# A change to a kernel

A Trainium2 kernel in raw Bass. Each change is traced through the code before it is run; then its result is given, and at the end why.

## The inputs

The reference program's inputs, by name, type and shape:

~~~text
L0_attn_a_x: float32 [1, 1024, 512]
L0_attn_a_wq_a: float32 [128, 512]
L0_attn_a_q_a_ln_w: float32 [128]
L0_attn_a_wq_b: float32 [4096, 128]
L0_attn_a_wkv_a: float32 [96, 512]
L0_attn_a_kv_a_ln_w: float32 [32]
L0_attn_a_wkv_b: float32 [6144, 32]
L0_attn_a_wo: float32 [512, 4096]
L0_attn_b_W_in: float32 [2048, 512]
L0_attn_b_conv_w: float32 [1024, 4]
L0_attn_b_conv_b: float32 [1024]
L0_attn_b_W_x: float32 [64, 1024]
L0_attn_b_W_dt: float32 [1024, 32]
L0_attn_b_b_dt: float32 [1024]
L0_attn_b_A_log: float32 [1024, 16]
L0_attn_b_D: float32 [1024]
L0_attn_b_W_out: float32 [512, 1024]
L0_ffn_W_gate: float32 [1376, 512]
L0_ffn_W_up: float32 [1376, 512]
L0_ffn_W_down: float32 [512, 1376]
~~~

## The kernel

This version passes the check below. Parts that the changes do not touch are left out, as marked.

~~~python
import math
from contextlib import ExitStack
import numpy as np
import concourse.bass as bass
from concourse import mybir
F32 = mybir.dt.float32
F32R = mybir.dt.float32r
BF16 = mybir.dt.bfloat16
ALU = mybir.AluOpType
ACT = mybir.ActivationFunctionType
AX_X = mybir.AxisListType.X
P = 128
S, DM = 1024, 512
NT = S // P
DC = DM // P
H, NOPE, ROPE, VD = 32, 64, 64, 128
QR, KVR = 128, 32
HG = 4
NG = H // HG
QW = ROPE + KVR
QK = QW + 1
SOFTMAX_SCALE = (NOPE + ROPE) ** -0.5 * (0.1 * math.log(128.0) + 1.0) ** 2
# ... lines 23 to 47 left out
        self.sem, self.base = handle, base
    def __call__(self, value):
        return self.sem, self.base + value
def layer(nc, x, wq_a, q_ln, wq_b, wkv_a, kv_ln, wkv_b, wo, w_in, conv_w, conv_b, w_x, w_dt, b_dt,
          a_log, d_skip, w_out, w_gate, w_up, w_down, rope_cos, rope_sin, out):
    top = ExitStack()
    def sb_in(stack, name, shape, dt=F32):
        return stack.enter_context(nc.sbuf_tensor(name, shape, dt))
    def sem(name):
        return top.enter_context(nc.semaphore(name))
    with top:
        bank = [top.enter_context(nc.psum_tensor(f"bank{i}", [P, 512], F32)) for i in range(8)]
        X = sb_in(top, "X", [P, NT, DM])
        XnT = sb_in(top, "XnT", [P, DC, S])
        ident = sb_in(top, "ident", [P, P])
        identb = sb_in(top, "identb", [P, P], BF16)
        ones = sb_in(top, "ones", [P, KVR])
# ... lines 65 to 79 left out
        def layer_norm(tag, load=None):
# ... lines 81 to 86 left out
            with nc.Block() as block:
                @block.vector
                def _(dve):
# ... lines 90 to 97 left out
                    for t in range(NT):
                        dve.tensor_scalar(Xn[:, t, :], X[:, t, :], meanvar[:, t, 0:1], rstd[:, t:t + 1],
                                          ALU.subtract, ALU.mult).then_inc(xn_done.sem, 1)
                @block.gpsimd
                def _(pool):
                    if load is not None:
                        pool.memset(neghalf[:], -0.5).then_inc(const_step, 1)
                        pool.memset(ident[:], 0.0).then_inc(const_step, 1)
                        pool.memset(ones[:], 1.0).then_inc(consts, 1)
# ... lines 107 to 110 left out
                        pool.tensor_copy(identb[:], ident[:]).then_inc(consts, 1)
                    pool.wait_ge(*aggr_done(NT))
                    pool.tensor_scalar(veps[:, 0:NT], meanvar[:, :, 1], 1e-5, None, ALU.add).then_inc(eps_done.sem, 1)
# ... lines 114 to 116 left out
                def _(pe):
# ... lines 118 to 126 left out
                def _(act):
# ... lines 128 to 132 left out
                def _(sp):
# ... lines 134 to 137 left out
        WQ = sb_in(att, "WQ", [P, H * QW])
        WVO = sb_in(att, "WVO", [P, NG, DM])
        QnT = sb_in(att, "QnT", [P, S])
        KTM = sb_in(att, "KTM", [P, NT, QK])
        KTh = sb_in(att, "KTh", [QK, S], F32R)
        KTl = sb_in(att, "KTl", [QK, S], F32R)
        cosT = sb_in(att, "cosT", [P, NT, 2, 32])
        sinT = sb_in(att, "sinT", [P, NT, 2, 32])
        maskqk = sb_in(att, "maskqk", [P, P], BF16)
# ... lines 147 to 177 left out
        with nc.Block() as block:
            @block.sync
            def _(sp):
# ... lines 181 to 186 left out
                sp.dma_start(cosT[:], rope_cos.rearrange("(t p) (a i) -> p t a i", p=P, a=2)).then_inc(ld_small, 16)
                sp.dma_start(sinT[:], rope_sin.rearrange("(t p) (a i) -> p t a i", p=P, a=2)).then_inc(ld_small, 16)
                sp.dma_start(qlnw[:], q_ln.rearrange("(a r) -> a r", a=1).to_broadcast([P, QR])).then_inc(ld_small, 16)
                sp.dma_start(kvlnw[:], kv_ln.rearrange("(a r) -> a r", a=1).to_broadcast([P, KVR])).then_inc(ld_small, 16)
                wo_rows = wo.rearrange("(c p) k -> p c k", p=P)
                HW = H * VD // 2
                for half in range(2):
                    if half:
                        sp.wait_ge(wo_used, 1)
                    sp.dma_start(wo_nat[:], wo_rows[:, :, half * HW:(half + 1) * HW]).then_inc(ld_wo[half], 16)
            @block.gpsimd
            def _(pool):
                pool.memset(maskqk[:], 0.0).then_inc(masks0, 1)
# ... lines 200 to 205 left out
                pool.memset(KTM[:, :, QW:QK], 1.0).then_inc(ktm_done, 1)
                pool.wait_ge(ms_done, 2)
                pool.tensor_scalar(veps[:, 0:NT], ms[:, 0:NT], 1.0 / QR, 1e-6, ALU.mult, ALU.add).then_inc(rs_step, 1)
                pool.tensor_scalar(veps[:, NT:], ms[:, NT:], 1.0 / KVR, 1e-6, ALU.mult, ALU.add).then_inc(rs_step, 1)
# ... lines 210 to 212 left out
            def _(pe):
                pe.wait_ge(ld_a, 32)
                for c in range(DC):
# ... lines 216 to 218 left out
                    pe.transpose(bank[c % 2][:, QR:NQW], wkva_nat[:, c * P:(c + 1) * P],
                                 ident[0:KVR + ROPE, 0:KVR + ROPE]).then_inc(evac_in, 1)
# ... lines 221 to 239 left out
                for g in range(NG):
                    pe.wait_ge(ld_wo[g // 4], 16)
                    for j in range(HG):
# ... lines 243 to 245 left out
                        for c in range(DC):
                            last = pe.transpose(bank[4 + h % 2][:, c * P:(c + 1) * P],
                                                wo_nat[:, c, (h % 16) * VD:(h % 16 + 1) * VD], ident[:])
# ... lines 249 to 251 left out
                    pe.wait_ge(wot_done, HG * (g + 1))
                    if g >= 2:
                        pe.wait_ge(wvo_done, g - 1)
                    for j in range(HG):
                        last = pe.matmul(bank[6 + g % 2][32 * j:32 * j + 32, :], wv_nat[:, HG * g + j, :],
                                         woT[:, g % 2, j, :], start=True, stop=True)
                    last.then_inc(wvo_psum, 1)
                pe.wait_ge(evac_out, DC + NG)
                pe.wait_ge(qn_done, 1)
                for i in range(2):
                    for k in range(4):
                        last = pe.transpose(bank[i][:, k * P:(k + 1) * P], QAn[:, 4 * i + k, :], ident[:])
                    last.then_inc(evac_in, 1)
                pe.wait_ge(ktm_done, 3)
                pe.wait_ge(evac_out, DC + NG)
                for i in range(2):
                    for k in range(4):
                        last = pe.transpose(bank[2 + i][0:QK, k * P:(k + 1) * P], KTM[:, 4 * i + k, :], ident[:])
                    last.then_inc(kt_psum, 1)
            @block.scalar
            def _(act):
                for c in range(DC):
                    act.wait_ge(evac_in, c + 1)
                    act.copy(WaT[:, c, :], bank[c % 2][:, 0:NQW]).then_inc(evac_out, 1)
                for g in range(NG):
                    act.wait_ge(evac_in, DC + g + 1)
                    dst = WQ[:, g * HG * QW:(g + 1) * HG * QW].rearrange("p (j w) -> p j w", j=HG)
                    src = bank[g % 2][:, 0:HG * ROPE].rearrange("p (j w) -> p j w", j=HG)
                    for a in range(2):
                        act.copy(dst[:, :, 32 * a:32 * a + 32], src[:, :, a:ROPE:2])
                    act.copy(dst[:, :, ROPE:QW], bank[2 + g % 2][:, 0:HG * KVR].rearrange("p (j w) -> p j w", j=HG)).then_inc(evac_out, 1)
                for g in range(NG):
                    act.wait_ge(wvo_psum, g + 1)
                    act.copy(WVO[:, g, :], bank[6 + g % 2][:]).then_inc(wvo_done, 1)
                for i in range(2):
                    act.wait_ge(evac_in, DC + NG + i + 1)
                    act.copy(QnT[:, i * 512:(i + 1) * 512], bank[i][:]).then_inc(evac_out, 1)
                for i in range(2):
                    act.wait_ge(kt_psum, i + 1)
                    act.copy(KTh[:, i * 512:(i + 1) * 512], bank[2 + i][0:QK, :]).then_inc(kth_done, 1)
            @block.vector
            def _(dve):
# ... lines 294 to 297 left out
                dve.tensor_tensor(SQ[:], QA[:, :, 0:QR + KVR], QA[:, :, 0:QR + KVR], ALU.mult).then_inc(sq_done, 1)
                dve.wait_ge(sq_done, 1)
                dve.tensor_reduce(ms[:, 0:NT], SQ[:, :, 0:QR], AX_X, ALU.add).then_inc(ms_done, 1)
                dve.tensor_reduce(ms[:, NT:], SQ[:, :, QR:], AX_X, ALU.add).then_inc(ms_done, 1)
                dve.wait_ge(ld_small, 64)
                pairs = QA[:, :, QR + KVR:].rearrange("p t (i a) -> p t a i", a=2)
                for a in range(2):
                    dve.tensor_tensor(RAk[:, :, a, :], pairs[:, :, a, :], cosT[:, :, a, :], ALU.mult)
                    last = dve.tensor_tensor(RBk[:, :, a, :], pairs[:, :, 1 - a, :], sinT[:, :, a, :], ALU.mult)
                last.then_inc(kstep, 1)
                dve.wait_ge(kstep, 1)
                dve.tensor_tensor(KTM[:, :, 0:ROPE], RAk[:].rearrange("p t a i -> p t (a i)"),
                                  RBk[:].rearrange("p t a i -> p t (a i)"), ALU.add).then_inc(ktm_done, 1)
                dve.wait_ge(rs_done, 1)
                dve.tensor_tensor(SQ[:, :, 0:QR], QA[:, :, 0:QR], rs[:, 0:NT].unsqueeze(2).to_broadcast([P, NT, QR]),
                                  ALU.mult).then_inc(kstep, 1)
                dve.tensor_tensor(SQ[:, :, QR:], QA[:, :, QR:QR + KVR],
                                  rs[:, NT:].unsqueeze(2).to_broadcast([P, NT, KVR]), ALU.mult).then_inc(kstep, 1)
                dve.wait_ge(kstep, 3)
                dve.tensor_tensor(QAn[:], SQ[:, :, 0:QR], qlnw[:].unsqueeze(1).to_broadcast([P, NT, QR]),
                                  ALU.mult).then_inc(qn_done, 1)
                dve.tensor_tensor(KTM[:, :, ROPE:QW], SQ[:, :, QR:], kvlnw[:].unsqueeze(1).to_broadcast([P, NT, KVR]),
                                  ALU.mult).then_inc(ktm_done, 1)
                for h in range(H):
                    dve.wait_ge(wot_psum, h + 1)
                    if h >= 2 * HG:
                        dve.wait_ge(wvo_psum, h // HG - 1)
                    if h == 15:
                        dve.tensor_copy(woT[:, (h // HG) % 2, h % HG, :], bank[4 + h % 2][:]).then_inc(wot_done, 1)
                        dve.wait_ge(wot_done, 16)
                        dve.sem_inc(wo_used, 1)
                    else:
                        dve.tensor_copy(woT[:, (h // HG) % 2, h % HG, :], bank[4 + h % 2][:]).then_inc(wot_done, 1)
                for i in range(2):
                    dve.wait_ge(kth_done, i + 1)
                    dve.tensor_tensor(KTl[:, i * 512:(i + 1) * 512], bank[2 + i][0:QK, :],
                                      KTh[:, i * 512:(i + 1) * 512].bitcast(F32), ALU.subtract).then_inc(ktl_done, 1)
        core = ExitStack()
        OT = sb_in(core, "OT", [P, NG * S])
        QT = [(sb_in(core, f"QTh{i}", [QK, HG * P], F32R), sb_in(core, f"QTl{i}", [QK, HG * P], F32R)) for i in range(4)]
        Qtm = [sb_in(core, f"Qtm{i}", [P, HG, QW]) for i in range(2)]
        RA = [sb_in(core, f"RA{i}", [P, HG, 2, 32]) for i in range(2)]
# ... lines 340 to 573 stand in the diff
                @block.tensor
                def _(pe):
                    for i, t in enumerate(tiles):
                        if i >= 2:
                            pe.wait_ge(*added(i - 1))
                        for k in range(n):
                            last = pe.matmul(bank[i % 2][:], lhs(k, t), rhs(k), start=(k == 0), stop=(k == n - 1))
                        last.then_inc(psum_full.sem, 1)
                @block.vector
                def _(dve):
                    for i, t in enumerate(tiles):
                        dve.wait_ge(*psum_full(i + 1))
                        dve.tensor_tensor(X[:, t, :], bank[i % 2][:], X[:, t, :], ALU.add).then_inc(added.sem, 1)
        project_onto_x("attn", lambda g, t: OT[:, g * S + t * P:g * S + (t + 1) * P], lambda g: WVO[:, g, :], NG)
        def ffn(tag):
            layer_norm(tag)
            mem = ExitStack()
            WgT = sb_in(mem, f"WgT_{tag}", [P, DC, FF])
            WuT = sb_in(mem, f"WuT_{tag}", [P, DC, FF])
            WdT = sb_in(mem, f"WdT_{tag}", [P, FT, DM])
            nat = [sb_in(mem, f"nat{i}_{tag}", [P, FT * DM]) for i in range(2)]
            HT = sb_in(mem, f"HT_{tag}", [P, FT, CH])
            SG = [sb_in(mem, f"SG{i}_{tag}", [P, CH]) for i in range(2)]
            mem.close()
            ld = [again(f"ffn_ld{i}", 16 if i == 2 else 32) for i in range(3)]
            nat_free = again("nat_free", 1)
            tp, td = again("wt_psum", 3 * FT), again("wt_done", 3 * FT)
            gate_psum, up_psum, silu_done, h_done = (again(n, NCH * FT) for n in
                                                     ("gate_psum", "up_psum", "silu_done", "h_done"))
            down_psum, down_added = again("down_psum", NT), again("down_added", NT)
            rows = [min(P, FF - f * P) for f in range(FT)]
            FULL = FF // P
            with nc.Block() as block:
                @block.sync
                def _(sp):
                    for i, w in enumerate((w_gate, w_up)):
# ... lines 610 to 616 left out
                def _(pe):
                    i = 0
                    for m in range(2):
                        pe.wait_ge(*ld[m](32))
                        for f in range(FT):
# ... lines 622 to 624 left out
                            for c in range(DC):
                                last = pe.transpose(bank[i % 2][:, c * P:c * P + rows[f]],
                                                    v[0:rows[f], f, c * P:(c + 1) * P], ident[0:rows[f], 0:rows[f]])
# ... lines 628 to 631 left out
                    for f in range(FT):
                        pe.wait_ge(*td(i - 1))
                        for c in range(DC):
                            last = pe.transpose(bank[i % 2][0:rows[f], c * P:(c + 1) * P],
                                                v[:, c, f * P:f * P + rows[f]], ident[:])
# ... lines 637 to 660 left out
                def _(act):
                    for i in range(3 * FT):
                        m, f = divmod(i, FT)
                        act.wait_ge(*tp(i + 1))
                        if m < 2:
                            act.copy((WgT, WuT)[m][:, :, f * P:f * P + rows[f]],
                                     bank[i % 2][:].rearrange("p (c n) -> p c n", c=DC)[:, :, 0:rows[f]]).then_inc(td.sem, 1)
                        else:
                            act.copy(WdT[0:rows[f], f, :], bank[i % 2][0:rows[f], :]).then_inc(td.sem, 1)
                        if i == FT - 1:
                            act.wait_ge(*td(FT))
                            act.sem_inc(nat_free.sem, 1)
# ... lines 673 to 679 left out
                def _(dve):
                    for ch in range(NCH):
                        for f in range(FT):
# ... lines 683 to 687 left out
                            dve.tensor_tensor(HT[0:rows[f], f, :], bank[4 + n % 2][0:rows[f], :],
                                              SG[n % 2][0:rows[f], :], ALU.mult).then_inc(h_done.sem, 1)
                        for k in range(TPC):
                            t = ch * TPC + k
                            dve.wait_ge(*down_psum(t + 1))
                            dve.tensor_tensor(X[:, t, :], bank[6 + t % 2][:], X[:, t, :], ALU.add).then_inc(down_added.sem, 1)
# ... lines 694 to 725 left out
        with nc.Block() as block:
            @block.sync
            def _(sp):
                rows_in = w_in.rearrange("(q f p) d -> q p f d", p=P, q=4)
                for q in range(4):
# ... lines 731 to 733 left out
                    if q == 1:
# ... lines 735 to 739 left out
                        with nc.allow_non_contiguous_dma(reason="one value to a partition"):
                            for dst, src in ((convb, conv_b), (bdt, b_dt), (dsk, d_skip)):
                                sp.dma_start(dst[:], src.rearrange("(j p) -> p j", p=P)).then_inc(ld_v, 16)
            @block.tensor
            def _(pe):
# ... lines 745 to 786 left out
            def _(act):
                for i in range(16):
                    act.wait_ge(in_t, i + 1)
                    act.copy(WinT[:, :, i * P:(i + 1) * P], bank[i % 2][:].rearrange("p (c n) -> p c n", c=DC)).then_inc(in_e, 1)
                for j in range(DJ):
                    act.wait_ge(in_t, 17 + j)
                    act.copy(WoutT[:, j, :], bank[j % 2][:]).then_inc(in_e, 1)
                act.wait_ge(in_t, 25)
                act.copy(WxT[:].rearrange("p j w -> p (j w)"), bank[0][:]).then_inc(in_e, 1)
                for m in range(2):
                    act.wait_ge(in_t, 26 + m)
                    act.copy(WdtT[:, m * 512:(m + 1) * 512], bank[(1 + m) % 2][0:RK, :]).then_inc(in_e, 1)
                act.wait_ge(a_clamped, 1)
                act.activation(Aneg[:], Aneg[:], ACT.Exp).then_inc(a_step, 1)
# ... lines 801 to 807 left out
                for n in range(NCH * DJ):
# ... lines 809 to 813 left out
                    act.copy(XP[n % 2][:, KC - 1:], bank[2 + n % 2][:]).then_inc(xp_done, 1)
# ... lines 815 to 820 left out
            def _(pool):
# ... lines 822 to 835 left out
            def _(dve):
                dve.wait_ge(ld_v, 80)
                dve.tensor_scalar(Aneg[:], Aneg[:], A_LOG_MAX, None, ALU.min).then_inc(a_clamped, 1)
                for n in range(NCH * DJ):
# ... lines 840 to 845 left out
                    dve.tensor_scalar(a, XP[n % 2][:, KC - 1:], convw[:, j, KC - 1:KC], None, ALU.mult).then_inc(conv_step, 1)
                    for k in range(KC - 1):
                        dve.wait_ge(conv_step, 3 * n + k + 1)
                        dve.scalar_tensor_tensor(a, XP[n % 2][:, k:k + CH], convw[:, j, k:k + 1], a, ALU.mult,
                                                 ALU.add).then_inc(conv_done if k == KC - 2 else conv_step, 1)
        W3 = RK + 2 * NS
        for ch in range(NCH):
# ... lines 853 to 878 left out
            with nc.Block() as block:
                @block.tensor
                def _(pe):
# ... lines 882 to 897 left out
                def _(dve):
# ... lines 899 to 901 left out
                    dve.tensor_tensor(SSq[:], SS[:], SS[:], ALU.mult).then_inc(sx_step.sem, 1)
                    dve.wait_ge(*sx_step(2))
                    for i, (a, b) in enumerate(GROUPS):
                        dve.tensor_reduce(m3[:, i, :], SSq[:, :, a:b], AX_X, ALU.add).then_inc(sx_ms.sem, 1)
                    dve.wait_ge(*sx_r(1))
                    for i, (a, b) in enumerate(GROUPS):
                        dve.tensor_tensor(SSn[:, :, a:b], SS[:, :, a:b], r3[:, i, :].unsqueeze(2).to_broadcast([P, TPC, b - a]),
                                          ALU.mult).then_inc(sx_n.sem, 1)
                @block.gpsimd
                def _(pool):
# ... lines 912 to 919 left out
                def _(act):
# ... lines 921 to 930 left out
            with nc.Block() as block:
                @block.tensor
                def _(pe):
# ... lines 934 to 950 left out
                def _(act):
# ... lines 952 to 972 left out
                def _(pool):
# ... lines 974 to 981 left out
                def _(dve):
# ... lines 983 to 1035 left out
        with nc.Block() as block:
            @block.sync
            def _(sp):
# ... lines 1039 to 1055 left out
~~~

## The check

Each version is built for the chip and then run in the instruction-level simulator with its race detector on. The run must end, and the outputs must be finite and agree with the reference within bounds. A version can fail by a data race, a semaphore race, a deadlock, NaN or inf, wrong values, a read of memory that it has not written, or a refusal by the build. The simulator fills memory that was never written with NaN and refuses most reads of bytes that still belong to an earlier tile.

## Change 1, to the kernel above

~~~diff
--- before.py
+++ after.py
@@ -340,234 +340,296 @@
         RB = [sb_in(core, f"RB{i}", [P, HG, 2, 32]) for i in range(2)]
         mx = [sb_in(core, f"mx{i}", [P, HG, 2]) for i in range(2)]
         negm = [sb_in(core, f"negm{i}", [P, HG], BF16) for i in range(2)]
-        PT = [sb_in(core, f"PT{i}", [P, HG * P]) for i in range(4)]
+        NPT = 6
+        PT = [sb_in(core, f"PT{i}", [P, HG * P]) for i in range(NPT)]
+        PS = [sb_in(core, f"PS{i}", [P, HG * P]) for i in range(2)]
         rD = [sb_in(core, f"rD{i}", [P, P]) for i in range(2)]
         core.close()
         att.close()
-        q_psum, ra_done, lat_done, rope_done = sem("q_psum"), sem("ra_done"), sem("lat_done"), sem("rope_done")
+        q_psum, ra_done, rope_done = sem("q_psum"), sem("ra_done"), sem("rope_done")
         t_psum, qh_done, ql_done = sem("t_psum"), sem("qh_done"), sem("ql_done")
         p1_psum, p1_read, m_done, mrow_psum, mrow_done = (sem("p1_psum"), sem("p1_read"), sem("m_done"),
                                                           sem("mrow_psum"), sem("mrow_done"))
-        s_psum, p_done, pv_done, o_psum, rd_done, o_done = (sem("s_psum"), sem("p_done"), sem("pv_done"),
-                                                            sem("o_psum"), sem("rd_done"), sem("o_done"))
-        qlzero = sem("qlzero")
-        QB, TB, P1, ST, OD = 0, 1, (2, 3), (4, 5), (6, 7)
-        def unit(g, t):
-            return g * NT + t
-        def key_tile(g, t, k):
-            return g * (NT * (NT + 1) // 2) + (t * (t + 1) // 2 + k)
-        def max_chunks(t):
-            n = (t + 1) * P
-            if t == 0:
-                return [((0, 1), 0, n), ((2, 3), 0, n)]
-            if t == 1:
-                return [((0, 1), 0, n), ((2, 3), 0, n)]
-            return [((j,), a, min(n, a + 512) - a) for j in range(HG) for a in range(0, n, 512)]
-        CHUNKS = [len(max_chunks(t)) for t in range(NT)]
-        def chunk(g, t, i):
-            return g * sum(CHUNKS) + (sum(CHUNKS[:t]) + i)
-        def ahead(g, t, n):
-            return (g + (t + n) // NT, (t + n) % NT)
+        s_psum, p_done, pv_done, sum_done = sem("s_psum"), sem("p_done"), sem("pv_done"), sem("sum_done")
+        den_psum, rd_done, o_done, qlzero = sem("den_psum"), sem("rd_done"), sem("o_done"), sem("qlzero")
+        RING, TB, ST, OD = (0, 1), 2, (3, 4, 5), (6, 7)
+        ORDER = [7, 0, 6, 1, 5, 2, 4, 3]
+        UNITS, PAIR = NG * NT, NT + 1
+        STEPS = NT * (NT + 1) // 2
+        first_step = [sum(ORDER[i] + 1 for i in range(n)) for n in range(NT)]
+        def tile_of(n):
+            return ORDER[n % NT]
+        def unit_of(x):
+            i = max(i for i in range(NT) if first_step[i] <= x % STEPS)
+            return x // STEPS * NT + i, x % STEPS - first_step[i]
+        def step_of(n, k):
+            return n // NT * STEPS + first_step[n % NT] + k
+        def sums_through(x):
+            n, _ = unit_of(x)
+            return x + 1 - (n + 1)
+        def max_chunks(n):
+            keys = (tile_of(n) + 1) * P
+            if keys <= 256:
+                return [((0, 1), 0, keys), ((2, 3), 0, keys)]
+            return [((j,), a, min(keys, a + 512) - a) for j in range(HG) for a in range(0, keys, 512)]
+        CHUNKS = sum(len(max_chunks(i)) for i in range(NT))
+        def chunk_of(n, c):
+            return n // NT * CHUNKS + sum(len(max_chunks(i)) for i in range(n % NT)) + c
+        def side_work(x):
+            w, cur = x % PAIR, x // PAIR * 2
+            a1, b1, a2 = cur + 2, cur + 3, cur + 4
+            nb = len(max_chunks(b1))
+            todo = {0: [("project", b1, 0)], 1: [("transpose", a1, 0), ("maxrow", cur + 1, 0)],
+                    5: [("chunk", a1, 6), ("chunk", a1, 7), ("transpose", b1, 0)],
+                    6: [("maxrow", a1, 0)] + [("chunk", b1, c) for c in range(nb // 2)],
+                    7: [("chunk", b1, c) for c in range(nb // 2, nb)], 8: [("project", a2, 0)]}.get(w, [])
+            if 2 <= w <= 4:
+                todo = [("chunk", a1, 2 * w - 4), ("chunk", a1, 2 * w - 3)]
+            if x >= 2 and (x - 1 == NG * STEPS or unit_of(x - 2)[1] == tile_of(unit_of(x - 2)[0])):
+                todo = [("denominator", unit_of(x - 2)[0], 0)] + todo
+            return [e for e in todo if e[1] < UNITS]
+        PROLOGUE = ([("project", 0, 0), ("project", 1, 0), ("transpose", 0, 0)] + [("chunk", 0, c) for c in range(8)]
+                    + [("transpose", 1, 0)] + [("chunk", 1, c) for c in range(2)] + [("maxrow", 0, 0), ("project", 2, 0)])
+        ring = [e for e in PROLOGUE if e[0] in ("project", "chunk")]
+        for x in range(UNITS // NT * STEPS):
+            ring += [e for e in side_work(x) if e[0] in ("project", "chunk")]
+        place = {e: i for i, e in enumerate(ring)}
+        def groups(eng, prologue, step, epilogue=None):
+            prologue()
+            for x in range(STEPS):
+                step(x, lambda v, per: v)
+            with eng.Fori(1, NG - 1) as g:
+                for x in range(STEPS, 2 * STEPS):
+                    step(x, lambda v, per: g * per + (v - per))
+            for x in range((NG - 1) * STEPS, NG * STEPS):
+                step(x, lambda v, per: v)
+            if epilogue is not None:
+                epilogue()
         with nc.Block() as block:
             @block.tensor
             def _(pe):
-                def project(g, t):
-                    if not (isinstance(g, int) and unit(g, t) < 1):
-                        pe.wait_ge(lat_done, unit(g, t))
-                    pe.matmul(bank[QB][:, 0:HG * QW], QnT[:, t * P:(t + 1) * P],
-                              WQ[:, bass.ds(g * (HG * QW), HG * QW)], start=True, stop=True).then_inc(q_psum, 1)
-                def transpose_q(g, t):
-                    pe.wait_ge(rope_done, unit(g, t) + 1)
-                    pe.wait_ge(lat_done, unit(g, t) + 1)
-                    if not (isinstance(g, int) and unit(g, t) < 1):
-                        pe.wait_ge(ql_done, unit(g, t))
+                def ring_bank(e, at):
+                    i = place[e]
+                    if i >= 2:
+                        kind, n, c = ring[i - 2]
+                        if kind == "project":
+                            pe.wait_ge(ra_done, at(n + 1, NT))
+                        else:
+                            pe.wait_ge(p1_read, at(chunk_of(n, c) + 1, CHUNKS))
+                    return bank[RING[i % 2]]
+                def project(n, at):
+                    t = tile_of(n)
+                    b = ring_bank(("project", n, 0), at)
+                    pe.matmul(b[:, 0:HG * QW], QnT[:, t * P:(t + 1) * P],
+                              WQ[:, bass.ds(at(n // NT, 1) * (HG * QW), HG * QW)], start=True, stop=True).then_inc(q_psum, 1)
+                def transpose(n, at):
+                    pe.wait_ge(rope_done, at(n + 1, NT))
+                    if n >= 1:
+                        pe.wait_ge(ql_done, at(n, NT))
                     for j in range(HG):
-                        last = pe.transpose(bank[TB][0:QW, j * P:(j + 1) * P], Qtm[t % 2][:, j, :], ident[:])
+                        last = pe.transpose(bank[TB][0:QW, j * P:(j + 1) * P], Qtm[n % 2][:, j, :], ident[:])
                     last.then_inc(t_psum, 1)
-                def pass_one(g, t):
-                    qh = QT[t % 4][0]
-                    pe.wait_ge(qh_done, unit(g, t) + 1)
-                    for i, (heads, a, n) in enumerate(max_chunks(t)):
-                        b = bank[P1[i % 2]]
-                        if not (isinstance(g, int) and chunk(g, t, i) < 2):
-                            pe.wait_ge(p1_read, chunk(g, t, i) - 1)
-                        for s, j in enumerate(heads):
-                            diag = a + n == (t + 1) * P
-                            last = pe.matmul(b[:, s * n:(s + 1) * n], qh[0:QW, j * P:(j + 1) * P], KTh[0:QW, a:a + n],
-                                             start=(s == 0), stop=not diag, skip_group_check=True)
-                            if diag:
-                                last = pe.matmul(b[:, (s + 1) * n - P:(s + 1) * n], identb[:], maskqk[:],
-                                                 start=False, stop=True, skip_group_check=True)
-                        last.then_inc(p1_psum, 1)
-                def max_row(g, t):
-                    pe.wait_ge(m_done, unit(g, t) + 1)
-                    if not (isinstance(g, int) and unit(g, t) < 1):
-                        pe.wait_ge(mrow_done, unit(g, t))
+                def chunk(n, c, at):
+                    qh = QT[n % 4][0]
+                    heads, a, m = max_chunks(n)[c]
+                    b = ring_bank(("chunk", n, c), at)
+                    pe.wait_ge(qh_done, at(n + 1, NT))
+                    diag = a + m == (tile_of(n) + 1) * P
+                    for i, j in enumerate(heads):
+                        last = pe.matmul(b[:, i * m:(i + 1) * m], qh[0:QW, j * P:(j + 1) * P], KTh[0:QW, a:a + m],
+                                         start=(i == 0), stop=not diag, skip_group_check=True)
+                    if diag:
+                        for i in range(len(heads)):
+                            last = pe.matmul(b[:, (i + 1) * m - P:(i + 1) * m], identb[:], maskqk[:],
+                                             start=False, stop=True, skip_group_check=True)
+                    last.then_inc(p1_psum, 1)
+                def max_row(n, at):
+                    pe.wait_ge(m_done, at(n + 1, NT))
+                    if n >= 1:
+                        pe.wait_ge(mrow_done, at(n, NT))
                     for j in range(HG):
-                        last = pe.matmul(bank[TB][QW:QK, j * P:(j + 1) * P], negm[t % 2][:, j:j + 1], identb[:],
+                        last = pe.matmul(bank[TB][QW:QK, j * P:(j + 1) * P], negm[n % 2][:, j:j + 1], identb[:],
                                          start=True, stop=True)
                     last.then_inc(mrow_psum, 1)
-                def scores(g, t, k):
-                    n = key_tile(g, t, k)
-                    b = bank[ST[(t * (t + 1) // 2 + k) % 2]]
-                    pe.wait_ge(p_done, n + 1)
-                    qh, ql = QT[t % 4]
+                def scores(x, at):
+                    n, k = unit_of(x)
+                    b = bank[ST[x % 3]]
+                    if x >= 3:
+                        pe.wait_ge(p_done, at(x - 2, STEPS))
+                    if k == 0:
+                        pe.wait_ge(mrow_done, at(n + 1, NT))
+                        pe.wait_ge(ql_done, at(n + 1, NT))
+                    qh, ql = QT[n % 4]
                     kt = slice(k * P, (k + 1) * P)
+                    diag = k == tile_of(n)
                     pe.matmul(b[:], KTh[:, kt], qh[:], start=True, stop=False)
                     pe.matmul(b[:], KTh[:, kt], ql[:], start=False, stop=False)
-                    last = pe.matmul(b[:], KTl[:, kt], qh[:], start=False, stop=(k != t))
-                    if k == t:
+                    last = pe.matmul(b[:], KTl[:, kt], qh[:], start=False, stop=not diag)
+                    if diag:
                         last = pe.matmul(b[:].rearrange("p (j n) -> p j n", j=HG), identb[:],
                                          maskkq[:].unsqueeze(1).to_broadcast([P, HG, P]), start=False, stop=True)
                     last.then_inc(s_psum, 1)
-                def values(g, t, k):
-                    n = key_tile(g, t, k)
-                    od, pt = bank[OD[t % 2]], PT[(t * (t + 1) // 2 + k) % 4]
-                    pe.wait_ge(p_done, n + 3)
+                def values(x, at):
+                    n, k = unit_of(x)
+                    pe.wait_ge(p_done, at(x + 1, STEPS))
+                    if k == 0 and n >= 2:
+                        pe.wait_ge(o_done, at(n - 1, NT))
                     for j in range(HG):
-                        pe.matmul(od[32 * j:32 * j + 32, 0:P], KTM[:, k, ROPE:QW], pt[:, j * P:(j + 1) * P],
-                                  start=(k == 0), stop=(k == t), skip_group_check=True)
+                        last = pe.matmul(bank[OD[n % 2]][32 * j:32 * j + 32, 0:P], KTM[:, k, ROPE:QW],
+                                         PT[x % NPT][:, j * P:(j + 1) * P], start=(k == 0), stop=(k == tile_of(n)),
+                                         skip_group_check=True)
+                    last.then_inc(pv_done, 1)
+                def denominator(n, at):
+                    t = tile_of(n)
+                    last_step = step_of(n, t)
+                    if t:
+                        pe.wait_ge(sum_done, at(sums_through(last_step), STEPS - NT))
+                    src = PS[n % 2] if t else PT[last_step % NPT]
                     for j in range(HG):
-                        last = pe.matmul(od[32 * j:32 * j + 32, P:2 * P], ones[:], pt[:, j * P:(j + 1) * P],
-                                         start=False, stop=(k == t), skip_group_check=True)
-                    last.then_inc(pv_done, 1)
-                    return last
-                def step(g, t, last_group):
-                    g2, t2 = ahead(g, t, 2)
-                    g1, t1 = ahead(g, t, 1)
-                    has2 = not (last_group and t + 2 >= NT)
-                    has1 = not (last_group and t + 1 >= NT)
-                    if has2:
-                        project(g2, t2)
-                    pe.wait_ge(mrow_done, unit(g, t) + 1)
-                    pe.wait_ge(ql_done, unit(g, t) + 1)
-                    pe.wait_ge(o_done, unit(g, t) + 1)
-                    half = (t + 1) // 2
-                    for k in range(t + 2):
-                        if k == half:
-                            if has1:
-                                max_row(g1, t1)
-                            if has2:
-                                transpose_q(g2, t2)
-                        if k <= t:
-                            scores(g, t, k)
-                        if k >= 1:
-                            values(g, t, k - 1)
-                    if has2:
-                        pass_one(g2, t2)
-                pe.sem_inc(p_done, 2)
-                pe.sem_inc(pv_done, 4)
-                pe.sem_inc(o_done, 2)
-                pe.wait_ge(qlzero, 4)
-                for t in range(2):
-                    project(0, t)
-                    transpose_q(0, t)
-                    pass_one(0, t)
-                max_row(0, 0)
-                with pe.Fori(0, NG - 1) as g:
-                    for t in range(NT):
-                        step(g, t, False)
-                for t in range(NT):
-                    step(NG - 1, t, True)
+                        last = pe.matmul(bank[OD[n % 2]][32 * j:32 * j + 32, P:2 * P], ones[:], src[:, j * P:(j + 1) * P],
+                                         start=False, stop=True, skip_group_check=True)
+                    last.then_inc(den_psum, 1)
+                def side(kind, n, c, at):
+                    if kind == "project":
+                        project(n, at)
+                    elif kind == "transpose":
+                        transpose(n, at)
+                    elif kind == "chunk":
+                        chunk(n, c, at)
+                    elif kind == "maxrow":
+                        max_row(n, at)
+                    else:
+                        denominator(n, at)
+                def prologue():
+                    pe.wait_ge(qlzero, 4)
+                    for e in PROLOGUE:
+                        side(*e, lambda v, per: v)
+                    for x in range(2):
+                        scores(x, lambda v, per: v)
+                def step(x, at):
+                    if x + 2 < NG * STEPS:
+                        scores(x + 2, at)
+                    values(x, at)
+                    for e in side_work(x):
+                        side(*e, at)
+                groups(pe, prologue, step, lambda: denominator(UNITS - 1, lambda v, per: v))
             @block.vector
             def _(dve):
-                def rope(g, t):
-                    q = bank[QB][:, 0:HG * QW].rearrange("p (j w) -> p j w", j=HG)
+                def rope(n, at):
+                    t = tile_of(n)
+                    q = bank[RING[place[("project", n, 0)] % 2]][:, 0:HG * QW].rearrange("p (j w) -> p j w", j=HG)
                     rot = q[:, :, 0:ROPE].rearrange("p j (a i) -> p j a i", a=2)
-                    dve.wait_ge(q_psum, unit(g, t) + 1)
-                    if not (isinstance(g, int) and unit(g, t) < 2):
-                        dve.wait_ge(rope_done, unit(g, t) - 1)
-                        dve.wait_ge(t_psum, unit(g, t) - 1)
-                    dve.tensor_tensor(RA[t % 2][:], rot, cosT[:, t].unsqueeze(1).to_broadcast([P, HG, 2, 32]), ALU.mult)
-                    dve.tensor_tensor(RB[t % 2][:], rot[:, :, ::-1, :],
+                    dve.wait_ge(q_psum, at(n + 1, NT))
+                    if n >= 2:
+                        dve.wait_ge(rope_done, at(n - 1, NT))
+                        dve.wait_ge(t_psum, at(n - 1, NT))
+                    dve.tensor_copy(Qtm[n % 2][:, :, ROPE:QW], q[:, :, ROPE:QW])
+                    dve.tensor_tensor(RA[n % 2][:], rot, cosT[:, t].unsqueeze(1).to_broadcast([P, HG, 2, 32]), ALU.mult)
+                    dve.tensor_tensor(RB[n % 2][:], rot[:, :, ::-1, :],
                                       sinT[:, t].unsqueeze(1).to_broadcast([P, HG, 2, 32]), ALU.mult).then_inc(ra_done, 1)
-                    dve.tensor_copy(Qtm[t % 2][:, :, ROPE:QW], q[:, :, ROPE:QW]).then_inc(lat_done, 1)
-                def low_part(g, t):
-                    qh, ql = QT[t % 4]
-                    dve.wait_ge(qh_done, unit(g, t) + 1)
+                def low_part(n, at):
+                    qh, ql = QT[n % 4]
+                    dve.wait_ge(qh_done, at(n + 1, NT))
                     dve.tensor_tensor(ql[0:QW, :], bank[TB][0:QW, :], qh[0:QW, :].bitcast(F32),
                                       ALU.subtract).then_inc(ql_done, 1)
-                def maxima(g, t):
-                    m = mx[t % 2]
-                    parts = -(-(t + 1) * P // 512)
-                    for i, (heads, a, n) in enumerate(max_chunks(t)):
-                        dve.wait_ge(p1_psum, chunk(g, t, i) + 1)
-                        dve.tensor_reduce(m[:, heads[0]:heads[-1] + 1, a // 512:a // 512 + 1],
-                                          bank[P1[i % 2]][:, 0:len(heads) * n].rearrange("p (s n) -> p s n", n=n),
-                                          AX_X, ALU.max).then_inc(p1_read, 1)
-                    dve.wait_ge(p1_read, chunk(g, t, CHUNKS[t]))
-                    if not (isinstance(g, int) and unit(g, t) < 2):
-                        dve.wait_ge(mrow_psum, unit(g, t) - 1)
-                    dve.tensor_reduce(negm[t % 2][:], m[:, :, 0:parts], AX_X, ALU.max, negate=True).then_inc(m_done, 1)
-                def normalize(g, t):
-                    od = bank[OD[t % 2]]
-                    dve.wait_ge(pv_done, key_tile(g, t, t) + 5)
-                    dve.reciprocal(rD[t % 2][:], od[:, P:2 * P]).then_inc(rd_done, 1)
-                    dve.wait_ge(rd_done, unit(g, t) + 1)
-                    dve.tensor_tensor(OT[:, bass.ds(g * S + t * P, P)], od[:, 0:P], rD[t % 2][:],
+                def maxima(n, c, at):
+                    m, chunks = mx[n % 2], max_chunks(n)
+                    heads, a, w = chunks[c]
+                    dve.wait_ge(p1_psum, at(chunk_of(n, c) + 1, CHUNKS))
+                    dve.tensor_reduce(m[:, heads[0]:heads[-1] + 1, a // 512:a // 512 + 1],
+                                      bank[RING[place[("chunk", n, c)] % 2]][:, 0:len(heads) * w].rearrange(
+                                          "p (s n) -> p s n", n=w), AX_X, ALU.max).then_inc(p1_read, 1)
+                    if c == len(chunks) - 1:
+                        dve.wait_ge(p1_read, at(chunk_of(n, c) + 1, CHUNKS))
+                        if n >= 2:
+                            dve.wait_ge(mrow_psum, at(n - 1, NT))
+                        dve.tensor_reduce(negm[n % 2][:], m[:, :, 0:a // 512 + 1], AX_X, ALU.max,
+                                          negate=True).then_inc(m_done, 1)
+                def normalize(n, at):
+                    od, t = bank[OD[n % 2]], tile_of(n)
+                    dve.wait_ge(den_psum, at(n + 1, NT))
+                    dve.reciprocal(rD[n % 2][:], od[:, P:2 * P]).then_inc(rd_done, 1)
+                    dve.wait_ge(rd_done, at(n + 1, NT))
+                    dve.tensor_tensor(OT[:, bass.ds(at(n // NT, 1) * S + t * P, P)], od[:, 0:P], rD[n % 2][:],
                                       ALU.mult).then_inc(o_done, 1)
-                def step(g, t, last_group):
-                    if not (last_group and t + 2 >= NT):
-                        rope(*ahead(g, t, 2))
-                        low_part(*ahead(g, t, 2))
-                    normalize(g, t)
-                    if not (last_group and t + 2 >= NT):
-                        maxima(*ahead(g, t, 2))
-                for i in range(4):
-                    dve.memset(QT[i][1][:].bitcast(F32), 0.0).then_inc(qlzero, 1)
-                dve.wait_ge(qlzero, 4)
-                for t in range(2):
-                    rope(0, t)
-                    low_part(0, t)
-                    maxima(0, t)
-                with dve.Fori(0, NG - 1) as g:
-                    for t in range(NT):
-                        step(g, t, False)
-                for t in range(NT):
-                    step(NG - 1, t, True)
+                def side(kind, n, c, at):
+                    if kind == "project":
+                        rope(n, at)
+                    elif kind == "transpose":
+                        low_part(n, at)
+                    elif kind == "chunk":
+                        maxima(n, c, at)
+                    elif kind == "denominator":
+                        normalize(n, at)
+                def prologue():
+                    for i in range(4):
+                        dve.memset(QT[i][1][:].bitcast(F32), 0.0).then_inc(qlzero, 1)
+                    dve.wait_ge(qlzero, 4)
+                    for e in PROLOGUE:
+                        side(*e, lambda v, per: v)
+                def step(x, at):
+                    for e in side_work(x):
+                        side(*e, at)
+                groups(dve, prologue, step, lambda: normalize(UNITS - 1, lambda v, per: v))
             @block.gpsimd
             def _(pool):
-                def rope_sum(g, t):
-                    pool.wait_ge(ra_done, unit(g, t) + 1)
-                    pool.tensor_tensor(Qtm[t % 2][:, :, 0:ROPE], RA[t % 2][:].rearrange("p j a i -> p j (a i)"),
-                                       RB[t % 2][:].rearrange("p j a i -> p j (a i)"), ALU.add).then_inc(rope_done, 1)
-                for t in range(2):
-                    rope_sum(0, t)
-                with pool.Fori(0, NG - 1) as g:
-                    for t in range(NT):
-                        rope_sum(*ahead(g, t, 2))
-                for t in range(NT - 2):
-                    rope_sum(*ahead(NG - 1, t, 2))
+                def rope_sum(n, at):
+                    pool.wait_ge(ra_done, at(n + 1, NT))
+                    pool.tensor_tensor(Qtm[n % 2][:, :, 0:ROPE], RA[n % 2][:].rearrange("p j a i -> p j (a i)"),
+                                       RB[n % 2][:].rearrange("p j a i -> p j (a i)"), ALU.add).then_inc(rope_done, 1)
+                def prologue():
+                    for kind, n, _ in PROLOGUE:
+                        if kind == "project":
+                            rope_sum(n, lambda v, per: v)
+                def step(x, at):
+                    for kind, n, _ in side_work(x):
+                        if kind == "project":
+                            rope_sum(n, at)
+                    n, k = unit_of(x)
+                    if k == 0:
+                        return
+                    pool.wait_ge(p_done, at(x + 1, STEPS))
+                    if k == 1 and n >= 2:
+                        pool.wait_ge(den_psum, at(n - 1, NT))
+                    if k >= 2:
+                        pool.wait_ge(sum_done, at(sums_through(x - 1), STEPS - NT))
+                    pool.tensor_tensor(PS[n % 2][:], PT[(x - 1) % NPT][:] if k == 1 else PS[n % 2][:], PT[x % NPT][:],
+                                       ALU.add).then_inc(sum_done, 1)
+                groups(pool, prologue, step)
             @block.scalar
             def _(act):
-                def high_part(g, t):
-                    act.wait_ge(t_psum, unit(g, t) + 1)
-                    act.copy(QT[t % 4][0][0:QW, :], bank[TB][0:QW, :]).then_inc(qh_done, 1)
-                def copy_max_row(g, t):
-                    act.wait_ge(mrow_psum, unit(g, t) + 1)
-                    act.copy(QT[t % 4][0][QW:QK, :], bank[TB][QW:QK, :]).then_inc(mrow_done, 1)
-                def probabilities(g, t, k):
-                    n, i = key_tile(g, t, k), t * (t + 1) // 2 + k
-                    act.wait_ge(s_psum, n + 1)
-                    act.wait_ge(pv_done, n + 1)
-                    act.activation(PT[i % 4][:], bank[ST[i % 2]][:], ACT.Exp, scale=SOFTMAX_SCALE).then_inc(p_done, 1)
-                def step(g, t, last_group):
-                    half = (t + 1) // 2
-                    for k in range(t + 1):
-                        if k == half:
-                            if not (last_group and t + 1 >= NT):
-                                copy_max_row(*ahead(g, t, 1))
-                            if not (last_group and t + 2 >= NT):
-                                high_part(*ahead(g, t, 2))
-                        probabilities(g, t, k)
-                for t in range(2):
-                    high_part(0, t)
-                copy_max_row(0, 0)
-                with act.Fori(0, NG - 1) as g:
-                    for t in range(NT):
-                        step(g, t, False)
-                for t in range(NT):
-                    step(NG - 1, t, True)
+                def high_part(n, at):
+                    act.wait_ge(t_psum, at(n + 1, NT))
+                    act.copy(QT[n % 4][0][0:QW, :], bank[TB][0:QW, :]).then_inc(qh_done, 1)
+                def copy_max_row(n, at):
+                    act.wait_ge(mrow_psum, at(n + 1, NT))
+                    act.copy(QT[n % 4][0][QW:QK, :], bank[TB][QW:QK, :]).then_inc(mrow_done, 1)
+                def probabilities(x, at):
+                    act.wait_ge(s_psum, at(x + 1, STEPS))
+                    if x >= NPT:
+                        n, k = unit_of(x - NPT)
+                        act.wait_ge(pv_done, at(x - NPT + 1, STEPS))
+                        y = x - NPT + 1 if unit_of(x - NPT + 1)[1] == 1 else x - NPT
+                        act.wait_ge(sum_done, at(sums_through(y), STEPS - NT))
+                        if tile_of(n) == 0:
+                            act.wait_ge(den_psum, at(n + 1, NT))
+                    act.activation(PT[x % NPT][:], bank[ST[x % 3]][:], ACT.Exp, scale=SOFTMAX_SCALE).then_inc(p_done, 1)
+                def side(kind, n, at):
+                    if kind == "transpose":
+                        high_part(n, at)
+                    elif kind == "maxrow":
+                        copy_max_row(n, at)
+                def prologue():
+                    for kind, n, _ in PROLOGUE:
+                        side(kind, n, lambda v, per: v)
+                    for x in range(2):
+                        probabilities(x, lambda v, per: v)
+                def step(x, at):
+                    if x + 2 < NG * STEPS:
+                        probabilities(x + 2, at)
+                    for kind, n, _ in side_work(x):
+                        side(kind, n, at)
+                groups(act, prologue, step)
         def project_onto_x(tag, lhs, rhs, n, tiles=range(NT)):
             psum_full, added = again("psum_full", len(tiles)), again("added", len(tiles))
             with nc.Block() as block:
~~~

### Trace

Step 1, the hunk in order.
- Buffers: `PT` grows from 4 to 6 slots of [128, 512] F32, and `PS` (2 slots) is new.
- Semaphores: `lat_done` and `o_psum` go; `sum_done` and `den_psum` arrive.
- Banks: `RING` 0,1; `TB` 2; `ST` 3,4,5; `OD` 6,7.
- Schedule: units follow `ORDER = [7, 0, 6, 1, 5, 2, 4, 3]`, flattened into 36 steps a group, with `side_work` and `PROLOGUE`. `groups` unrolls the first and last groups.
- PE: project and chunk share a ring. The denominator becomes one set of matmuls per unit. The initial `pe.sem_inc(p_done, 2)`, `pe.sem_inc(pv_done, 4)` and `pe.sem_inc(o_done, 2)` are removed.
- DVE: `rope` copies the latent part first; `normalize` waits on `den_psum`.
- Pool: it sums probabilities into `PS`.
- ACT: `probabilities` has new waits.

Step 2, space. `PT` adds two slots of 2048 bytes and `PS` adds two, so 8 KiB per partition. The visible attention tensors (X 16, XnT 16, WQ 12, WVO 16, OT 32, QT 16 KiB and smaller ones) are far below about 208 KiB. Some allocations are left out, so no exact total can be formed.

Step 3, the step numbering. `ORDER[i] + 1` gives lengths 8, 1, 7, 2, 6, 3, 5, 4. `first_step` is therefore 0, 8, 9, 16, 18, 24, 27, 32 and `STEPS` = 36. Steps 0..7 are unit 0 (tile 7), step 8 is unit 1 (tile 0), and steps 9..15 are unit 2 (tile 6). Each pair holds 9 steps, matching `PAIR`.

Step 4, the ring. Does bank parity survive the loop? A group has 8 projects. Chunks are 8 each for tiles 7, 6, 5, 4 (32), 2 each for tiles 0 and 1, and 4 each for tiles 2 and 3, making 44. The total of 52 is even, so `place[e] % 2` repeats from group to group. Reuse is guarded by `pe.wait_ge(ra_done, ...)` or `pe.wait_ge(p1_read, ...)` for the entry two back. That parity closes the question.

Step 5, the prologue by hand. PE issues project 0 and project 1, then transpose 0, which waits `rope_done` 1. DVE ropes 0 and 1, and Pool adds. ACT's `high_part(0)` waits `t_psum` 1, and DVE's `low_part(0)` follows `qh_done` 1. Chunk (0,0) is ring entry 2 and waits `ra_done` 1; chunks 0..7 drain through DVE `maxima`. Transpose 1 waits `ql_done` 1, already met. Max row 0 waits `m_done` 1. Project 2 waits for the ring entry two back, a chunk DVE has read. Scores 0 and 1 wait `mrow_done` 1 and `ql_done` 1. Nothing blocks here.

Step 6, the moved latent copy. With `lat_done` gone, who orders `dve.tensor_copy(Qtm[n % 2][:, :, ROPE:QW], ...)` before the PE transpose? The copy precedes the two products on the DVE queue; the last increments `ra_done`, Pool waits for it and increments `rope_done`, and transpose waits `pe.wait_ge(rope_done, at(n + 1, NT))`. The Trainium skill's PSUM page calls the VectorE queue strict FIFO, so a later DVE completion carries the copy.

Step 7, PSUM flags in `OD`. Values use `start=(k == 0)` on quadrant j, clearing that quadrant's bits over the bank. The denominator uses `start=False` into columns P:2P, whose bits have stayed clear since then, so by the Trainium skill's PSUM page it overwrites. The numbers are sound if denominator n lands before values of unit n+2 begin in the same bank. That makes the order of those two on the PE queue decisive.

Step 8, that order. The PE step is:
`scores(x + 2, at)`, `values(x, at)`, `for e in side_work(x): side(*e, at)`.
The denominator is in `side_work(x)` when `unit_of(x - 2)[1] == tile_of(unit_of(x - 2)[0])`, two steps after a unit's last step. Unit 0 ends at step 7, so `denominator(0)` belongs to `side_work(9)`: `unit_of(7)` = (0, 7) and `tile_of(0)` = 7. At x = 7 and x = 8 the test looks at steps 5 and 6, which are not last, so it comes no earlier.

Step 9, the wait in `values(9)`. `unit_of(9)` = (2, 0), so k = 0 and n = 2, and `if k == 0 and n >= 2: pe.wait_ge(o_done, at(n - 1, NT))` demands `o_done` >= 1. Who increments it? Only the last multiply in `normalize`: the old `pe.sem_inc(o_done, 2)` is gone. `normalize(0)` first runs `dve.wait_ge(den_psum, at(n + 1, NT))`, that is `den_psum` >= 1. `den_psum` is incremented only by `last.then_inc(den_psum, 1)` in `denominator`. The first such call is `denominator(0)`, which stands after `values(9)` on the same PE stream.

Step 10, can anything break the circle? PE waits inside `values(9)` for DVE; DVE waits in `normalize(0)` at its own step 9 for a PE matmul not yet issued. A semaphore wait holds the instructions behind it on the PE stream; the pull-ahead in the Trainium skill's tensor engine page covers weight loads only, with matmuls in program order. The prologue issues no denominator, and the epilogue's call is `denominator(UNITS - 1)`. The circle stays closed. It arises because unit 1 has one step; for a longer middle unit, such as unit 3 with two, denominator(2) at step 17 comes before unit 4's first values at step 18.

Step 11, is step 9 reached? `scores(8)` at x = 6 needs `mrow_done` 2, from max row 1 at x = 1. `scores(9)` at x = 7 needs `mrow_done` 3, from max row 2 at x = 6, and `ql_done` 3, from transpose 2 at x = 1. Both are issued earlier. ACT's `probabilities(6)` waits `pv_done` 1 and `sum_done` `sums_through(1)` = 1, which Pool gives at step 1. `probabilities(9)` waits `pv_done` 4 and `sum_done` 3. All of these are met, so PE arrives at `values(9)`.

Step 12, the rest briefly. Reuse of `PS` waits `den_psum` at k == 1. `PT[8 % 6]`, tile 0's only tile and so not summed by Pool, is protected by the `den_psum` wait in `probabilities(14)`. The new Pool operands `PT` and `PS` are in SBUF, as that engine requires. Scores rotate over three banks with `p_done` x - 2. No earlier unordered access was found in the first nine steps.

Step 13, weighing. The circle among `values(9)`, `normalize(0)` and `denominator(0)` holds on every schedule, in the first group and before any attention output is complete. The forecast is a hang, with PE waiting for `o_done` and DVE for `den_psum`.

Verdict before the run: it deadlocks (chance of passing: 3 in 100).

### Result

The version deadlocked.

~~~text
DeadlockException: Deadlock detected!
simulate(): machine quiescent with 43 timeline(s) still parked — deadlock:
  core 0 I-1023: parked on SemWait { wait: SyncWait { sync_type: semaphore, id: 154, ant_name: Some("o_done"), wait_mode: sem_ge_imm, wait_value: Some(1), wait_reg: None }, receive_overhead_ns: 29 }
  core 0 I-3126: parked on SemWait { wait: SyncWait { sync_type: semaphore, id: 152, ant_name: Some("den_psum"), wait_mode: sem_ge_imm, wait_value: Some(1), wait_reg: None }, receive_overhead_ns: 7 }
[cut]
~~~

## Trying a fix

Step 9 found it: o_done >= 1 is PE's wait in values(9), den_psum >= 1 is DVE's in normalize(0), and denominator(0) stands behind values(9). The message is cut afterwards. PE must issue a due denominator before that step's values; only its issue order needs changing.

~~~diff
--- before.py
+++ after.py
@@ -510,7 +510,12 @@
                     if x + 2 < NG * STEPS:
                         scores(x + 2, at)
+                    work = side_work(x)
+                    for e in work:
+                        if e[0] == "denominator":
+                            side(*e, at)
                     values(x, at)
-                    for e in side_work(x):
-                        side(*e, at)
+                    for e in work:
+                        if e[0] != "denominator":
+                            side(*e, at)
                 groups(pe, prologue, step, lambda: denominator(UNITS - 1, lambda v, per: v))
             @block.vector
~~~

denominator(0) needs sum_done 7, which Pool supplies at step 7 without values(9). DVE can then normalize unit 0 and release values(9). Elsewhere a denominator's step never follows the first step of unit n + 2, also across groups. Counts and space stay unchanged. The new earlier wait rests on Pool work two steps back, so no new circle appears. The remaining risk is a race or a build limit that the early hang hid. Chance of passing: 87 in 100.

The patched version passed the check.

The pass confirms that the circle is gone and that the later `sum_done`, `PS` and `PT` orders hold in the simulator; the patched version was not run on a chip. It cures the fault and keeps the schedule and the `o_done` wait. A due denominator's `sum_done` wait, which every tile but tile 0 has, now also holds that step's `values`. The condition in `side_work` that places denominators was another place to mend.

## Why change 1 failed

An instruction behind an unmet wait in one stream cannot satisfy that wait; the order of the printed code decides this. The kernel before the change issued the sums of `ones` inside `values`, so no closing work stood behind a wait for its own result. The removed seed `pe.sem_inc(o_done, 2)` is not the cause: the old wait for `unit(g, t) + 1` counted it, and the new one asks for two less and starts at unit 2. A chip would hang too, since the Trainium skill's hang-debugging page lists unsatisfiable semaphore waits as a cause.

The trace in hindsight. The forecast was right. Step 9 decided it, step 10 closed the circle and step 11 showed that PE reaches it; these three hold. The recounts agree: 36 steps a group, 52 ring entries, `sums_through(1)` = 1, `sums_through(3)` = 3, and unit 2 ending at step 15, so that denominator(2) comes at 17, before 18. Step 2 could form no exact space total, because some allocations are left out; the program was built and simulated, which settles that doubt. The failing run could not test the orders of steps 6, 7 and 12 past the hang. The patched version ran through them and passed.

To carry over. When a change delays a unit's closing work in a rotating schedule with units of unequal length, run the shortest unit by hand. Check that no wait for that work's result precedes, on the same engine, the instruction that starts it.
